# A change to a kernel

A Trainium2 kernel in raw Bass for eight cores. Each change is traced through the code before it is run; then its result is given, and at the end why.

## The inputs

From the reference program:

~~~python
kernel_name = 'mk_seq_postln_d1_jaxref_1024_d17573'
def setup_inputs(seed: int = 0):
    np.random.seed(seed)
    _w = jnp.asarray
    def _L0_attn_setup():
        import math
        import jax, jax.numpy as jnp
        import numpy as np
        DIM = 1024
        HID = 2048
        QKD = 128
        GSZ = 256
        NUM_BUCKETS = 32
        MAX_DIST = 128
        def _rel_pos_bias(rel_emb):
            pos = jnp.arange(GSZ)
            n = -(pos[None, :] - pos[:, None])
            nb = NUM_BUCKETS // 2
            ret = (n < 0).astype(jnp.int32) * nb
            n = jnp.abs(n)
            max_exact = nb // 2
            is_small = n < max_exact
            val_large = max_exact + (jnp.log(jnp.maximum(n, 1).astype(jnp.float32) / max_exact) / math.log(MAX_DIST / max_exact) * (nb - max_exact)).astype(jnp.int32)
            val_large = jnp.minimum(val_large, nb - 1)
            bucket = ret + jnp.where(is_small, n, val_large)
            return rel_emb[bucket, 0] * QKD ** 0.5
        key = jax.random.key(seed)
        ks = jax.random.split(key, 10)
        return {'x': jax.random.normal(ks[0], (4, 4096, DIM), dtype=jnp.float32), 'norm_g': jnp.ones((DIM,), jnp.float32), 'norm_b': jnp.zeros((DIM,), jnp.float32), 'W_h': 0.02 * jax.random.normal(ks[1], (DIM, HID * 2), jnp.float32), 'b_h': jnp.zeros((HID * 2,), jnp.float32), 'W_qk': 0.02 * jax.random.normal(ks[2], (DIM, QKD), jnp.float32), 'b_qk': jnp.zeros((QKD,), jnp.float32), 'qk_gamma': 1.0 + 0.02 * jax.random.normal(ks[3], (4, QKD), jnp.float32), 'qk_beta': jnp.zeros((4, QKD), jnp.float32), 'rel_emb': 0.02 * jax.random.normal(ks[4], (NUM_BUCKETS, 1), jnp.float32), 'W_o': 0.02 * jax.random.normal(ks[5], (HID, DIM), jnp.float32), 'b_o': jnp.zeros((DIM,), jnp.float32)}
    _L0_attn_in = _L0_attn_setup()
    def _L0_ffn_setup():
        import jax, jax.numpy as jnp
        import numpy as np
        HIDDEN = 1024
        INTER = 4096
        key = jax.random.key(seed)
        k1, k2, k3, k4, k5 = jax.random.split(key, 5)
        hidden_states = jax.random.normal(k1, (4, 2048, HIDDEN), dtype=jnp.float32)
        W1 = jax.random.normal(k2, (HIDDEN, INTER), dtype=jnp.float32) * (1.0 / np.sqrt(HIDDEN))
        b1 = jax.random.normal(k3, (INTER,), dtype=jnp.float32) * 0.02
        W2 = jax.random.normal(k4, (INTER, HIDDEN), dtype=jnp.float32) * (1.0 / np.sqrt(INTER))
        b2 = jax.random.normal(k5, (HIDDEN,), dtype=jnp.float32) * 0.02
        return {'hidden_states': hidden_states, 'W1': W1, 'b1': b1, 'W2': W2, 'b2': b2}
    _L0_ffn_in = _L0_ffn_setup()
    _d = {
        "L0_attn_x": _L0_attn_in["x"],
        "L0_attn_norm_g": _L0_attn_in["norm_g"],
        "L0_attn_norm_b": _L0_attn_in["norm_b"],
        "L0_attn_W_h": _L0_attn_in["W_h"],
        "L0_attn_b_h": _L0_attn_in["b_h"],
        "L0_attn_W_qk": _L0_attn_in["W_qk"],
        "L0_attn_b_qk": _L0_attn_in["b_qk"],
        "L0_attn_qk_gamma": _L0_attn_in["qk_gamma"],
        "L0_attn_qk_beta": _L0_attn_in["qk_beta"],
        "L0_attn_rel_emb": _L0_attn_in["rel_emb"],
        "L0_attn_W_o": _L0_attn_in["W_o"],
        "L0_attn_b_o": _L0_attn_in["b_o"],
        "L0_ffn_W1": _L0_ffn_in["W1"],
        "L0_ffn_b1": _L0_ffn_in["b1"],
        "L0_ffn_W2": _L0_ffn_in["W2"],
        "L0_ffn_b2": _L0_ffn_in["b2"],
    }
    _x0 = _d["L0_attn_x"]
    _d["L0_attn_x"] = jax.random.normal(jax.random.fold_in(jax.random.key(seed), 1), (8, 4096, 1024), dtype=_x0.dtype)
    del _x0
    return _d
~~~

## The kernel

This version passes the check below. Parts that the changes do not touch are left out, as marked.

~~~python
import numpy as np
import ml_dtypes
import concourse.bass as bass
import concourse.mybir as mybir
from concourse.bass_utils import run_bass_kernel_spmd
F32 = mybir.dt.float32
BF16 = mybir.dt.bfloat16
AF = mybir.ActivationFunctionType
ALU = mybir.AluOpType
DM = 1024
HID = 2048
QKD = 128
GSZ = 256
NTOK = 4096
NBUCK = 32
MAXD = 128
EPS = 1e-5
NT = 32
NB = 8
NU = 128
LAG = 8
ORDER = (6, 7, 0, 1, 2, 3, 4, 5)
def tok_tile(t):
    return 4 * ORDER[t // 4] + t % 4
P_NG, P_NB, P_BQK, P_QG, P_QB, P_BG, P_B1, P_N = 0, 8, 16, 17, 21, 25, 41, 73
def unit(u):
    if u < 32:
        return u % 8, u // 8
    return u // 4, u % 4
def v_bank(u):
    return (4, 5, 0, 1, 2, 3)[u % 6] if u < 12 else 4 + u % 2
def bias_slot(u):
    return (5, 5, 6, 6, 6, 7, 7, 7)[u] if u < 8 else u
def linkv_at(u):
    if u < 16:
        return ()
    if u < 24:
        return (2 * u - 32, 2 * u - 31)
    return (u - LAG,)
def t_slot(t):
    if t < 8:
        return (0, 0, 0, 1, 3, 4, 5, 6)[t]
    if t < 12:
        return (16, 19, 22, 25)[t - 8]
    return 16 * (t // 4) - 22 + 4 * (t % 4)
def stat_slot(t):
    return (9, 12, 18)[t - 8] if t < 11 else t_slot(t - 1)
def aff_slot(b):
    return 16 * b - 4
def qk_slot(b):
    return (10, 14)[b] if b < 2 else 16 * b
def lkt_slot(b):
    return (13, 17)[b] if b < 2 else 16 * b + 4
def pieces_before(t):
    return min(16, max(0, (t - 8) * 16 // 23))
def tiles_at(u):
    return [t for t in range(8) if t_slot(t) == u]
def block_at(slot_of, u):
    for b in range(NB):
        if slot_of(b) == u:
            return b
    return None
def build_program():
    nc = bass.Bass("TRN2", target_bir_lowering=False, dynamic_dma_scratch_size=4096)
    def din(name, shape, dtype=F32):
        return nc.dram_tensor(name, shape, dtype, kind="ExternalInput").ap()
    def dtmp(name, shape, dtype):
        return nc.dram_tensor(name, shape, dtype, kind="Internal").ap()
    x_h = din("x", [NTOK, DM])
    prm_h = din("prm", [128, P_N + 64])
    bv_h = din("bv", [128, HID])
    bo_h = din("bo", [128, DM])
    b2_h = din("b2", [128, DM])
    wv0_h = din("wv0", [4, 128, 1024])
    wv_h = din("wv", [3, 128, 4096])
    wg_h = din("wg", [4, 128, 4096])
    wqk_h = din("wqk", [128, 1024])
    wo_h = din("wo", [2, 128, 8192])
    w1_h = din("w1", [8, 128, 4096])
    w2_h = din("w2", [2, 128, 16384])
    rel_h = din("relt", [128, 512])
    out_h = nc.dram_tensor("out", [NTOK, DM], F32, kind="ExternalOutput").ap()
    v_sp = dtmp("v_sp", [NT, 128, HID], BF16)
    hd_sp = dtmp("hd_sp", [NB, 128, 1536], BF16)
    x2_sp = dtmp("x2_sp", [NTOK, DM], F32)
    x2b_sp = dtmp("x2b_sp", [NTOK, DM], BF16)
    w2_sp = dtmp("w2_sp", [2, 128, 16384], BF16)
    base = (nc.sbuf_base + 63) // 64 * 64
    def at(name, off, cols, dtype):
        return nc.alloc_sbuf_tensor_at(name, [128, cols], dtype, offset=base + off)
# ... lines 91 to 109 left out
    wvf = at("wvf", 98304, 4096, F32)
    vse = at("vse", 98304 + 16384, 4 * 2048, BF16)
    wqkf = at("wqkf", 135168 + 82944, 1024, F32)
    n0s = at("n0s", 16384, 8 * 1024, BF16)
    xs = at("xs", 32768, 8 * 1024, F32)
    wv = at("wvs", o, 4 * 4096, BF16)
    xt = at("xt", o + 32768, 3 * 1024, F32)
    n0 = at("n0", o + 45056, 2 * 1024, BF16)
# ... lines 118 to 140 left out
    for i in range(8):
        if i == 6:
            pb.append(nc.alloc_psum_tensor("pb6", [128, 1024], BF16))
        else:
            pb.append(nc.alloc_psum_tensor(f"pb{i}", [128, 512], F32))
    pT = pb[6]
    pT7 = pb[7][:, 0:256].bitcast(BF16)
    def sem(name):
        return nc.alloc_semaphore(name)
    def sems(name, n):
        return [nc.alloc_semaphore(f"{name}{i}") for i in range(n)]
    d_prm, d_rel, d_wqk, d_bo, d_b2 = (sem(n) for n in ("d_prm", "d_rel", "d_wqk", "d_bo", "d_b2"))
    d_xs = sems("d_xs", 8)
    d_x = sems("d_x", 3)
    d_wvf = sems("d_wvf", 4)
    d_wv = sems("d_wv", 4)
    d_bv = sems("d_bv", 4)
    d_wg = sems("d_wg", 4)
    d_wo = sems("d_wo", 2)
    d_T = sems("d_T", 2)
    d_vse = sem("d_vse")
    d_vst = sems("d_vst", 3)
    d_hst = sems("d_hst", 2)
    d_hr = sems("d_hr", 2)
    d_v = sems("d_v", 4)
    d_xr = sems("d_xr", 4)
    d_x2o = sems("d_x2o", 4)
    d_xbo = sems("d_xbo", 4)
    d_w1 = sems("d_w1", 8)
    d_w2p = sems("d_w2p", 8)
    d_w2 = sems("d_w2", 6)
    d_xfm = sems("d_xfm", 2)
    d_x2r = sems("d_x2r", 4)
    d_out = sems("d_out", 4)
    names = ("s_init s_initp s_zero s_wca s_wcq s_bn s_mv s_ve s_rs s_nm s_n0 s_T s_nfa s_nfd s_aff s_vmm s_vad s_vsi s_lkv s_qk s_qks "
             "s_lk s_hd s_lkT s_lkt "
             "s_lba s_lbd s_g s_gsi s_q s_gat s_sim s_sma s_att s_wo s_xb s_pre s_x2bf s_x2f s_x2b "
             "s_w1 s_h1 s_w2 s_pr3 s_no3").split()
    S = {n: sem(n) for n in names}
    def ring(t, n):
        return t % n, t // n
    def v_buffer(w):
        if w < 16:
            return vse[:, w * 512:(w + 1) * 512]
        i = ((w // 4 - 4) % 3) * 4 + w % 4
        return vst[:, i * 512:(i + 1) * 512]
    def v_stored(q):
        i, n = ring(q - 4, 3)
        return d_vst[i], 16 * (n + 1)
    def wt(eng, s, v):
        if v > 0:
            eng.wait_ge(S[s] if isinstance(s, str) else s, v)
    def bn_half(ve, src, k, h):
        c = (k % 4) * 12 + 6 * h
        wt(ve, "s_mv", k - 3)
        ve.bn_stats(bnst[:, c:c + 6], src[:, 512 * h:512 * h + 512]).then_inc(S["s_bn"], 1)
    def bn_whole(ve, k):
        c = (k % 4) * 12
        wt(ve, "s_bn", 2 * k + 2)
        if k < 2 * NT + 8:
            wt(ve, "s_nm", k - 7)
        else:
            wt(ve, "s_no3", 2 * (k - 2 * NT - 7))
        m = (k % 8) * 2
        ve.bn_aggr(mv[:, m:m + 2], bnst[:, c:c + 12]).then_inc(S["s_mv"], 1)
    def bn_stats(ve, src, k):
        bn_half(ve, src, k, 0)
        bn_half(ve, src, k, 1)
        bn_whole(ve, k)
    def add_eps(gp, k):
        j = k % 8
        wt(gp, "s_mv", k + 1)
        gp.tensor_scalar(veps[:, j:j + 1], mv[:, 2 * j + 1:2 * j + 2], EPS, None, ALU.add).then_inc(S["s_ve"], 1)
    def power(gp, k):
        j = k % 8
        wt(gp, "s_ve", k + 1)
        gp.tensor_tensor(rstd[:, j:j + 1], veps[:, j:j + 1], mhalf[:, 0:1], ALU.pow).then_inc(S["s_rs"], 1)
    def rs_chain(gp, k):
        add_eps(gp, k)
        power(gp, k)
    def shift(gp, k):
        j = k % 8
        wt(gp, "s_rs", k + 1)
        gp.tensor_scalar(nmr[:, j:j + 1], mv[:, 2 * j:2 * j + 1], rstd[:, j:j + 1], -1.0,
                         ALU.mult, ALU.mult).then_inc(S["s_nm"], 1)
    def nfm_tok(t, c):
        b, i = divmod(t, 4)
        o_ = b * 4096 + c * 512 + i * 128
        return nfm[:, o_:o_ + 128]
    def acts_share(t):
        return 4 if t < 3 else 5
    def columns_at(t, c):
        n = acts_share(t)
        return pT[:, c * 128:(c + 1) * 128] if c < n else pT7[:, (c - n) * 128:(c - n + 1) * 128]
    def x_tile(t):
        if t < 8:
            return xs[:, t * 1024:(t + 1) * 1024]
        i = (t - 8) % 3
        return xt[:, i * 1024:(i + 1) * 1024]
    def x_landed(eng, t):
        if t < 8:
            eng.wait_ge(d_xs[t], 16)
        else:
            i, n = ring(t - 8, 3)
            eng.wait_ge(d_x[i], 16 * (n + 1))
    def n0_tile(t):
        if t < 8:
            return n0s[:, t * 1024:(t + 1) * 1024]
        return n0[:, (t % 2) * 1024:(t % 2 + 1) * 1024]
    def emit_sync(sy):
        def load_x_first(t):
            sy.dma_start(out=x_tile(t), in_=x_h[t * 128:(t + 1) * 128, :]).then_inc(d_xs[t], 16)
        def load_bv(s):
            sy.dma_start(out=bv[:, s * 512:(s + 1) * 512],
                         in_=bv_h[:, s * 512:(s + 1) * 512]).then_inc(d_bv[s], 16)
        def load_wv_first(c):
            sy.dma_start(out=wvf[:, c * 1024:(c + 1) * 1024],
                         in_=wv0_h[c, :, :]).then_inc(d_wvf[c], 16)
        load_x_first(0)
        load_x_first(1)
        sy.dma_start(out=prm[:], in_=prm_h[:, :]).then_inc(d_prm, 16)
        load_wv_first(0)
        load_x_first(2)
        load_wv_first(1)
        load_x_first(3)
        load_wv_first(2)
        load_wv_first(3)
        load_x_first(4)
        load_x_first(5)
        load_x_first(6)
        load_bv(0)
        load_x_first(7)
        load_bv(1)
        sy.dma_start(out=wqkf[:], in_=wqk_h[:, :]).then_inc(d_wqk, 16)
        load_bv(2)
        load_bv(3)
        def load_x(t):
            i, n = ring(t - 8, 3)
            if t >= 11:
                wt(sy, "s_n0", t - 2)
            sy.dma_start(out=xt[:, i * 1024:(i + 1) * 1024], in_=x_h[t * 128:(t + 1) * 128, :]).then_inc(d_x[i], 16)
        def columns(t):
            wt(sy, "s_n0", t + 1)
            if t == 8:
                wt(sy, "s_T", 8)
            b, i = divmod(t, 4)
            dst = nfm[:, b * 4096:(b + 1) * 4096].rearrange("p (c t) -> p c t", c=8)[:, :, i * 128:(i + 1) * 128]
            sy.dma_start_transpose(out=dst, in_=n0_tile(t)).then_inc(d_T[t % 2], 16)
        def store_v(q):
            wt(sy, "s_vsi", 4 * q + 4)
            if q < 4:
                src, landed = vse[:, q * 2048:(q + 1) * 2048], d_vse
            else:
                i = (q - 4) % 3
                src, landed = vst[:, i * 2048:(i + 1) * 2048], d_vst[i]
            if q < 8:
                s, t0 = q // 2, (q % 2) * 4
                dst = bass.AP(v_sp.tensor, t0 * 128 * HID + s * 512, [[HID, 128], [128 * HID, 4], [1, 512]])
            else:
                dst = v_sp[q, :, :]
            sy.dma_start(out=dst, in_=src).then_inc(landed, 16)
        def store_h(b):
            i, n = ring(b, 2)
            wt(sy, "s_hd", b + 1)
            sy.dma_start(out=hd_sp[b, :, :], in_=hst[:, i * 1536:(i + 1) * 1536]).then_inc(d_hst[i], 16)
        wt(sy, "s_n0", 6)
        load_x(8)
        load_x(9)
        load_x(10)
        for u in range(0, NU + 6):
            for t in range(8, NT):
                if t_slot(t) == u:
                    columns(t)
                    if t + 3 < NT:
                        load_x(t + 3)
            if u == 12:
                sy.dma_start(out=biasT[:], in_=rel_h[:, :]).then_inc(d_rel, 16)
            if u >= 5 and (u - 5) % 4 == 0 and (u - 5) // 4 < NT:
                store_v((u - 5) // 4)
            for b in range(NB):
                if qk_slot(b) + 3 == u and b < 6:
                    store_h(b)
            if u == 119:
                for i in range(2):
                    wt(sy, d_T[i], 16 * 12)
                for t in range(4):
                    q = tok_tile(t)
                    sy.wait_ge(*v_stored(q))
                    sy.dma_start(out=vb[:, t * 2048:(t + 1) * 2048], in_=v_sp[q, :, :]).then_inc(d_v[t], 16)
        def load_xr(t):
            i, n = ring(t, 4)
            if n:
                wt(sy, d_x2o[i], 16 * n)
            sy.dma_start(out=xr[:, i * 1024:(i + 1) * 1024], in_=x_h[tok_tile(t) * 128:(tok_tile(t) + 1) * 128, :]).then_inc(d_xr[i], 16)
        def load_heads(b):
            i, n = ring(b, 2)
            wt(sy, d_hst[i], 16 * (ORDER[b] // 2 + 1))
            sy.dma_start(out=hring[:, i * 1536:(i + 1) * 1536], in_=hd_sp[ORDER[b], :, :]).then_inc(d_hr[i], 16)
        wt(sy, "s_vmm", NU)
        wt(sy, "s_vad", NU)
        wt(sy, "s_lkv", NU)
        for t in range(4):
            load_xr(t)
        sy.dma_start(out=bo[:], in_=bo_h[:, :]).then_inc(d_bo, 16)
        sy.dma_start(out=b2[:], in_=b2_h[:, :]).then_inc(d_b2, 16)
        wt(sy, d_vse, 16 * 4)
        for q in (29, 30, 31):
            sy.wait_ge(*v_stored(q))
        def store_x2(t):
            i, n = ring(t, 4)
            wt(sy, "s_x2b", t + 1)
            sy.dma_start(out=x2_sp[t * 128:(t + 1) * 128, :], in_=xr[:, i * 1024:(i + 1) * 1024]).then_inc(d_x2o[i], 16)
        def store_x2bf(t):
            i, n = ring(t, 4)
            wt(sy, "s_x2bf", t + 1)
            sy.dma_start(out=x2b_sp[t * 128:(t + 1) * 128, :],
                         in_=x2bf[:, i * 1024:(i + 1) * 1024]).then_inc(d_xbo[i], 16)
        def load_xfm(b):
            i, n = ring(b, 2)
            for k in range(4):
                wt(sy, d_xbo[k], 16 * (b + 1))
            sy.dma_start_transpose(out=xfm[:, i * 4096:(i + 1) * 4096].rearrange("p (c t) -> p c t", c=8),
                                   in_=x2b_sp[b * 512:(b + 1) * 512, :]).then_inc(d_xfm[i], 16)
        def load_w2(part, h, j):
            dst, lo, n = ((w2a, 0, 16), (w2b, 16, 8), (w2c, 24, 8))[part]
            c = lo * 512 + j * 2048
            wt(sy, d_w2p[4 * h + c // 4096], 16 * 4)
            sy.dma_start(out=dst[:, h * n * 512 + j * 2048:h * n * 512 + (j + 1) * 2048],
                         in_=w2_sp[h, :, c:c + 2048]).then_inc(d_w2[2 * part + h], 16)
        for b in range(NB):
# ... lines 371 to 374 left out
            if b + 1 < NB:
# ... lines 376 to 378 left out
                if b + 2 < NB:
                    load_heads(b + 2)
            else:
                wt(sy, "s_gat", 16 * NB)
                load_xfm(0)
            for t in range(4 * b, 4 * b + 4):
                store_x2bf(t)
                store_x2(t)
                if b == NB - 1 and t == 4 * b:
                    load_xfm(1)
                if b == NB - 1 and t < 4 * b + 3:
                    load_w2(0, 0, t % 4)
        rest = [(0, 0, 3), (2, 0, 0), (2, 0, 1), (1, 0, 0), (1, 0, 1)]
        rest += [(0, 1, 0), (0, 1, 1), (0, 1, 2), (0, 1, 3), (2, 1, 0), (2, 1, 1), (1, 1, 0), (1, 1, 1)]
        for n, (part, h, j) in enumerate(rest):
            wt(sy, "s_w1", 2 * n)
            if (part, h, j) == (1, 0, 0):
                wt(sy, "s_wo", 8 * NB)
            load_w2(part, h, j)
        for b in range(NB):
            for t in range(4 * b, 4 * b + 4):
                i = t % 4
                if b == 0:
                    wt(sy, d_x2o[i], 16 * 8)
                else:
                    wt(sy, d_out[i], 16 * b)
                sy.dma_start(out=xr[:, i * 1024:(i + 1) * 1024], in_=x2_sp[t * 128:(t + 1) * 128, :]).then_inc(d_x2r[i], 16)
            if b + 2 < NB:
                wt(sy, "s_w1", 32 * b + 32)
                load_xfm(b + 2)
            for t in range(4 * b, 4 * b + 4):
                i = t % 4
                r = tok_tile(t) * 128
                if t == NT - 1:
                    for h in range(2):
                        wt(sy, "s_no3", 2 * t + h + 1)
                        sy.dma_start(out=out_h[r:r + 128, h * 512:(h + 1) * 512],
                                     in_=xr[:, i * 1024 + h * 512:i * 1024 + (h + 1) * 512]).then_inc(d_out[i], 16)
                else:
                    wt(sy, "s_no3", 2 * t + 2)
                    sy.dma_start(out=out_h[r:r + 128, :], in_=xr[:, i * 1024:(i + 1) * 1024]).then_inc(d_out[i], 16)
        for i in range(4):
            wt(sy, d_out[i], 16 * (8 + i // 3))
    def emit_gpsimd(gp):
        gp.memset(mhalf[:], -0.5).then_inc(S["s_initp"], 1)
        def load_wv(s):
            for c in (0, 2048):
                gp.dma_start(out=wv[:, s * 4096 + c:s * 4096 + c + 2048],
                             in_=wv_h[s - 1, :, c:c + 2048]).then_inc(d_wv[s], 16)
        wt(gp, "s_initp", 1)
        def norm0(t):
            j = t % 8
            if t != 7:
                rs_chain(gp, t)
            x_landed(gp, t)
            shift(gp, t)
            if t == 6:
                add_eps(gp, t + 1)
            wt(gp, "s_nm", t + 1)
            if t >= 10:
                wt(gp, d_T[t % 2], 16 * ((t - 8) // 2))
            gp.tensor_scalar(n0_tile(t), x_tile(t), rstd[:, j:j + 1], nmr[:, j:j + 1],
                             ALU.mult, ALU.add).then_inc(S["s_n0"], 1)
            if t == 6:
                power(gp, t + 1)
        def head_lk(b):
            wt(gp, "s_qks", b + 1)
            wt(gp, "s_init", 1)
            wt(gp, "s_lkT", b)
            gp.tensor_scalar(lkfm[:], qkf[:], gs[:, 3:4], bs[:, 3:4], ALU.mult, ALU.add).then_inc(S["s_lk"], 1)
        def heads(b):
            i, n = ring(b, 2)
            if n:
                wt(gp, d_hst[i], 16 * n)
            for k, h in ((0, 0), (1, 2)):
                gp.tensor_scalar(hst[:, i * 1536 + k * 512:i * 1536 + (k + 1) * 512], qkf[:],
                                 gs[:, h:h + 1], bs[:, h:h + 1], ALU.mult, ALU.add)
            gp.tensor_scalar(hst[:, i * 1536 + 1024:i * 1536 + 1536], qkf[:],
                             gs[:, 1:2], bs[:, 1:2], ALU.mult, ALU.add).then_inc(S["s_hd"], 1)
        def load_wo(j, p):
            c = p * 1024
            gp.dma_start(out=wo[:, j * 8192 + c:j * 8192 + c + 1024],
                         in_=wo_h[j, :, c:c + 1024]).then_inc(d_wo[j], 16)
        for t in range(NT):
            norm0(t)
            if t == 3:
                load_wv(1)
            if t == 7:
                load_wv(2)
                load_wv(3)
            if t in (8, 9):
                head_lk(t - 8)
                heads(t - 8)
            if t % 4 == 1 and t >= 13:
                head_lk(t // 4 - 1)
                heads(t // 4 - 1)
            for k in range(pieces_before(t), pieces_before(t + 1)):
                j, c = k // 4, (k % 4) * 1024
                gp.dma_start(out=wg[:, j * 4096 + c:j * 4096 + c + 1024],
                             in_=wg_h[j, :, c:c + 1024]).then_inc(d_wg[j], 16)
        wt(gp, "s_wca", 8)
        for p in range(8):
            if p == 4:
                head_lk(7)
                heads(7)
            wt(gp, "s_vmm", 108 + 2 * p)
            load_wo(0, p)
        def load_w1(k, j):
            o_ = ORDER[k] * 4096 + j * 1024
            gp.dma_start(out=w1[:, o_:o_ + 1024], in_=w1_h[k, :, j * 1024:(j + 1) * 1024]).then_inc(d_w1[k], 16)
        def cast_w2(p):
            h, c = p // 16, (p % 16) * 1024
            gp.dma_start(out=w2_sp[h, :, c:c + 1024], in_=w2_h[h, :, c:c + 1024]).then_inc(d_w2p[p // 4], 16)
        for b in range(NB):
            for e in range(16):
                if b and e in (0, 4, 8, 12):
                    wt(gp, "s_g", 16 * b + e)
                    load_w1(b - 1, e // 4)
                if b == 0 and e < 8:
                    if e == 0:
                        wt(gp, "s_lkv", 16)
                        wt(gp, d_vse, 16 * 4)
                    wt(gp, "s_g", e)
                    load_wo(1, e)
                if e in ((10, 14), (2, 5, 7, 10, 14), ())[min(b, 1) + b // (NB - 1)]:
                    wt(gp, "s_g", 16 * b + e)
                    cast_w2((e - 10) // 4 if b == 0 else 5 * b - 3 + (2, 5, 7, 10, 14).index(e))
            for t in range(4 * b, 4 * b + 4):
                if b == NB - 1:
                    wt(gp, "s_g", 16 * NB)
                    load_w1(7, t % 4)
                rs_chain(gp, NT + t)
                i = t % 4
                if t >= 8:
                    wt(gp, "s_x2f", t - 7)
                shift(gp, NT + t)
                if t == 0:
                    gp.wait_ge(d_b2, 16)
                wt(gp, "s_x2f", t + 1)
                gp.tensor_tensor(xr[:, i * 1024:(i + 1) * 1024], xr[:, i * 1024:(i + 1) * 1024], b2[:],
                                 ALU.add).then_inc(S["s_x2b"], 1)
        for t in range(NT):
            rs_chain(gp, 2 * NT + t)
    def emit_tensor(te):
        def warm(n):
            wt(te, "s_zero", 1)
            for _ in range(n):
                te.matmul(pb[3][:], vst[:, 0:128], vst[:, 128:640], start=True, stop=True)
        def transposes(t):
            wt(te, "s_n0", t + 1)
            if t == 0:
                te.wait_ge(d_prm, 16)
            wt(te, "s_nfa", t)
            wt(te, "s_nfd", t)
            src = n0_tile(t)
            for c in range(8):
                mm = te.transpose(columns_at(t, c), src[:, c * 128:(c + 1) * 128], ident)
            mm.then_inc(S["s_T"], 1)
        def qk(b):
            wt(te, "s_wcq", 1)
            wt(te, "s_nfa", 8)
            wt(te, "s_nfd", 8)
            wt(te, "s_aff", b - 1)
            for c in range(8):
                o_ = b * 4096 + c * 512
                mm = te.matmul(pb[7][:], wqk[:, c * 128:(c + 1) * 128], nfm[:, o_:o_ + 512],
                               start=(c == 0), stop=(c == 7))
            mm.then_inc(S["s_qk"], 1)
        def lk_transpose(b):
            wt(te, "s_lk", b + 1)
            for i in range(4):
                mm = te.transpose(pT[:, i * 128:(i + 1) * 128], lkfm[:, i * 128:(i + 1) * 128], ident)
            mm.then_inc(S["s_lkT"], 1)
        def v_unit(u):
            t, s = unit(u)
            if t == 0:
                if s:
                    te.wait_ge(d_wv[s], 16 * 2)
            if s == 0:
                wt(te, "s_nfa", min(t + 1, 8))
                wt(te, "s_nfd", min(t + 1, 8))
                wt(te, "s_aff", t // 4 - 1)
            wt(te, "s_vad", max([p + 1 for p in range(u) if v_bank(p) == v_bank(u)], default=0))
            for c in range(8):
                if u == 0:
                    wt(te, "s_wca", c + 1)
                mm = te.matmul(pb[v_bank(u)][:], nfm_tok(t, c), wv[:, s * 4096 + c * 512:s * 4096 + (c + 1) * 512],
                               start=(c == 0), stop=(c == 7))
            mm.then_inc(S["s_vmm"], 1)
        def linkv_unit(w):
            t, s = unit(w)
            wt(te, "s_vsi", w + 1)
            wt(te, "s_lkt", t // 4 + 1)
            l_ = (t // 4 % 2) * 512 + (t % 4) * 128
            te.matmul(pb[s][:], lktm[:, l_:l_ + 128], v_buffer(w),
                      start=(t == 0), stop=(t == NT - 1)).then_inc(S["s_lkv"], 1)
        def sim(k):
            b, g = divmod(k, 2)
            if b < 2:
                wt(te, "s_hd", ORDER[b] + 1)
            else:
                wt(te, d_hr[b % 2], 16 * (b // 2))
            if k == 0:
                wt(te, "s_qks", 8)
            wt(te, "s_sma", k)
            o_ = (b % 2) * 1536
# ... lines 585 to 591 left out
        for u in range(NU):
            for t in tiles_at(u):
                for b in range(NB):
                    if lkt_slot(b) < u and (t == 0 or lkt_slot(b) >= t_slot(t - 1)):
                        wt(te, "s_lkt", b + 1)
                    if qk_slot(b) < u and (t == 0 or qk_slot(b) >= t_slot(t - 1)):
                        wt(te, "s_qks", b + 1)
                transposes(t)
                if t < 2:
# ... lines 601 to 614 left out
        def gate_mm(b, e):
            n = 16 * b + e
            if b == 0 and e % 4 == 0:
                te.wait_ge(d_wg[e // 4], 16 * 4)
            wt(te, "s_gsi", n - 1)
# ... lines 620 to 648 left out
        def wo_mm(t, h):
            b, i = divmod(t, 4)
            if t == 0:
                te.wait_ge(d_wo[h], 16 * 8)
            wt(te, "s_pre", 2 * t + h - 1)
            for k in range(16):
                if i == 0 and h == 0:
                    wt(te, "s_gat", 16 * b + k + 1)
                mm = te.matmul(pb[2 + h][:], gated[:, k * 512 + i * 128:k * 512 + (i + 1) * 128],
                               wo[:, h * 8192 + k * 512:h * 8192 + (k + 1) * 512], start=(k == 0), stop=(k == 15))
            mm.then_inc(S["s_wo"], 1)
        for b in range(NB):
            lag = 2 if b == 0 else 1
            for e in range(16):
                gate_mm(b, e)
                if b == 0 and e == 0:
                    for u in range(NU - LAG, NU):
                        linkv_unit(u)
# ... lines 667 to 670 left out
            for i in range(4):
                wo_mm(4 * b + i, 0)
                wo_mm(4 * b + i, 1)
                if i < 2 and b + 1 < NB:
                    sim(2 * b + 2 + i)
        for b in range(NB):
            wt(te, d_xfm[b % 2], 16 * (b // 2 + 1))
            for ci in range(32):
                n = 32 * b + ci
                if b == 0 and ci % 4 == 0:
                    te.wait_ge(d_w1[ci // 4], 16 * 4)
                if n < 2:
# ... lines 683 to 690 left out
            for i in range(4):
                t = 4 * b + i
                for h in range(2):
                    if t == 0:
                        wt(te, "s_gat", 16 * NB)
                        wt(te, "s_pre", 2 * NT)
                    wt(te, "s_pr3", 2 * (t - 2) + h + 1)
                    ps = pb[(i % 2) * 2 + h]
                    for ci in range(32):
                        if t == 0 and ci in (0, 16, 24):
                            part = (0, 16, 24).index(ci)
                            te.wait_ge(d_w2[2 * part + h], 16 * (4, 2, 2)[part])
                        if i == 0 and h == 0:
                            wt(te, "s_h1", 32 * b + ci + 1)
                        if ci < 16:
                            w_ = w2a[:, h * 8192 + ci * 512:h * 8192 + (ci + 1) * 512]
                        elif ci < 24:
                            w_ = w2b[:, h * 4096 + (ci - 16) * 512:h * 4096 + (ci - 15) * 512]
                        else:
                            w_ = w2c[:, h * 4096 + (ci - 24) * 512:h * 4096 + (ci - 23) * 512]
                        mm = te.matmul(ps[:], h1[:, ci * 512 + i * 128:ci * 512 + (i + 1) * 128], w_,
                                       start=(ci == 0), stop=(ci == 31))
                    mm.then_inc(S["s_w2"], 1)
    def emit_scalar(sc):
        sc.wait_ge(S["s_initp"], 1)
        sc.activation(mhalf[:, 1:2], mhalf[:, 0:1], AF.Silu)
        def cast_wv(c):
            sc.wait_ge(d_wvf[c // 2], 16)
            sc.copy(wv[:, c * 512:(c + 1) * 512], wvf[:, c * 512:(c + 1) * 512]).then_inc(S["s_wca"], 1)
        sc.wait_ge(d_prm, 16)
        def nfm_evict(t):
            wt(sc, "s_T", t + 1)
            for c in range(acts_share(t)):
                a = sc.activation(nfm_tok(t, c), columns_at(t, c), AF.Identity,
                                  bias=prm[:, P_NB + c:P_NB + c + 1], scale=prm[:, P_NG + c:P_NG + c + 1])
            a.then_inc(S["s_nfa"], 1)
        def v_silu(w):
            if w % 4 == 0 and w >= 28:
                sc.wait_ge(*v_stored(w // 4 - 3))
                wt(sc, "s_lkv", w - 8)
            wt(sc, "s_vad", w + 1)
            sc.activation(v_buffer(w), vtmp[:, (w % 3) * 512:(w % 3 + 1) * 512], AF.Silu).then_inc(S["s_vsi"], 1)
        for u in range(NU):
            for t in tiles_at(u):
                nfm_evict(t)
                for c in ((0, 1), (2, 3, 4, 5, 6, 7))[t] if t < 2 else ():
                    cast_wv(c)
            if u == 8:
                sc.wait_ge(d_wqk, 16)
                sc.copy(wqk[:], wqkf[:]).then_inc(S["s_wcq"], 1)
            if (b := block_at(qk_slot, u)) is not None:
                wt(sc, "s_qk", b + 1)
                wt(sc, "s_hd", b)
                sc.activation(qkf[:], pb[7][:], AF.Silu, bias=prm[:, P_BQK:P_BQK + 1]).then_inc(S["s_qks"], 1)
            for w in range(u + 1):
                if bias_slot(w) == u:
                    v_silu(w)
        def gate_silu(b, e):
            n = 16 * b + e
            wt(sc, "s_g", n + 1)
            wt(sc, "s_gat", n - 2)
            if n == 0:
                wt(sc, "s_vsi", NU)
            sc.activation(gate[:, (n % 3) * 512:(n % 3 + 1) * 512], pb[4 + n % 2][:], AF.Silu,
                          bias=prm[:, P_BG + e:P_BG + e + 1]).then_inc(S["s_gsi"], 1)
        def x2_f32(t):
            i, k = t % 4, (NT + t) % 8
            wt(sc, "s_nm", NT + t + 1)
            wt(sc, "s_x2bf", t + 1)
            sc.activation(xr[:, i * 1024:(i + 1) * 1024], xr[:, i * 1024:(i + 1) * 1024], AF.Identity,
                          bias=nmr[:, k:k + 1], scale=rstd[:, k:k + 1]).then_inc(S["s_x2f"], 1)
        for b in range(NB):
            for e in range(16):
                gate_silu(b, e)
                if b == 0 and e == 0:
                    wt(sc, "s_lkv", NU)
                    sc.wait_ge(*v_stored(30))
                    for s in range(2):
                        sc.copy(linkv[:, s * 512:(s + 1) * 512], pb[s][:]).then_inc(S["s_lba"], 1)
                if b and e == 2:
                    x2_f32(4 * b - 1)
            for i in range(4):
                if i:
                    x2_f32(4 * b + i - 1)
        for b in range(NB):
            for ci in range(32):
                n = 32 * b + ci
                if b == 0 and ci == 4:
                    x2_f32(NT - 1)
                wt(sc, "s_w1", n + 1)
                sc.activation(h1[:, ci * 512:(ci + 1) * 512], pb[4 + n % 2][:], AF.Relu,
                              bias=prm[:, P_B1 + ci:P_B1 + ci + 1]).then_inc(S["s_h1"], 1)
    def emit_vector(ve):
        def scale_heads():
            ve.wait_ge(d_prm, 16)
            for h, scl in ((0, 1.0 / GSZ), (1, 1.0 / NTOK), (2, 1.0), (3, 1.0)):
                ve.tensor_scalar(gs[:, h:h + 1], prm[:, P_QG + h:P_QG + h + 1], scl, None, ALU.mult)
                i_ = ve.tensor_scalar(bs[:, h:h + 1], prm[:, P_QB + h:P_QB + h + 1], scl, None, ALU.mult)
            i_.then_inc(S["s_init"], 1)
        def stats_a(t):
            x_landed(ve, t)
            bn_stats(ve, x_tile(t), t)
        def nfm_evict(t):
            wt(ve, "s_T", t + 1)
            for c in range(acts_share(t), 8):
                a = ve.tensor_scalar(nfm_tok(t, c), columns_at(t, c),
                                     prm[:, P_NG + c:P_NG + c + 1], prm[:, P_NB + c:P_NB + c + 1],
                                     ALU.mult, ALU.add)
            a.then_inc(S["s_nfd"], 1)
        def affine(b, half):
            for i in range(2):
                wt(ve, d_T[i], 16 * (2 * b - 2))
            for c in range(4 * half, 4 * half + 4):
                o_ = b * 4096 + c * 512
                a = ve.tensor_scalar(nfm[:, o_:o_ + 512], nfm[:, o_:o_ + 512],
                                     prm[:, P_NG + c:P_NG + c + 1], prm[:, P_NB + c:P_NB + c + 1],
                                     ALU.mult, ALU.add)
            if half:
                a.then_inc(S["s_aff"], 1)
        def attn(k):
            b, g = divmod(k, 2)
            wt(ve, "s_sim", k + 1)
            wt(ve, "s_att", k)
            if k == 0:
                wt(ve, "s_hd", 8)
                wt(ve, "s_init", 2)
            ve.tensor_tensor(sims[:], pb[7][:], biasT[:], ALU.add).then_inc(S["s_sma"], 1)
            wt(ve, "s_sma", k + 1)
            if b >= 2:
                wt(ve, "s_q", 16 * (b - 1))
            a_ = ((b + 1) % 2) * 1024 + g * 512
            ve.scalar_tensor_tensor(attnT[:, a_:a_ + 512], sims[:], 0.0, sims[:], ALU.max, ALU.mult).then_inc(S["s_att"], 1)
        def v_bias(w):
            t, s = unit(w)
            if t == 0:
                ve.wait_ge(d_bv[s], 16)
            wt(ve, "s_vmm", w + 1)
            wt(ve, "s_vsi", w - 2)
            ve.tensor_tensor(vtmp[:, (w % 3) * 512:(w % 3 + 1) * 512], pb[v_bank(w)][:],
                             bv[:, s * 512:(s + 1) * 512], ALU.add).then_inc(S["s_vad"], 1)
        ve.memset(vst[:, 0:640], 0.0).then_inc(S["s_zero"], 1)
        stats_a(0)
        stats_a(1)
        scale_heads()
        for u in range(NU):
            for t in tiles_at(u):
                nfm_evict(t)
                if t < 3:
                    stats_a(t + 2)
            if 1 <= u < 4:
                stats_a(u + 4)
            for t in range(8, NT):
                if stat_slot(t) == u:
                    stats_a(t)
            for b in range(2, NB):
                if u in (aff_slot(b), aff_slot(b) + 1):
                    affine(b, u - aff_slot(b))
            if u == 40:
                ve.wait_ge(d_rel, 16)
                ve.tensor_scalar(biasT[:], biasT[:], float(QKD) ** 0.5, None, ALU.mult).then_inc(S["s_init"], 1)
            if (b := block_at(lkt_slot, u)) is not None:
                wt(ve, "s_lkT", b + 1)
                if b >= 2:
                    wt(ve, "s_lkv", max(w for w in range(NU) if unit(w)[0] // 4 == b - 2) + 1)
                ve.tensor_copy(lktm[:, (b % 2) * 512:(b % 2 + 1) * 512], pT[:, 0:512]).then_inc(S["s_lkt"], 1)
            if u in (123, 126):
                attn((u - 123) // 3)
            for w in range(u + 1):
                if bias_slot(w) == u:
                    v_bias(w)
        def product(b, e):
            n = 16 * b + e
            wt(ve, "s_q", n + 1)
            wt(ve, "s_gsi", n + 1)
            ve.tensor_tensor(gated[:, e * 512:(e + 1) * 512], pb[n % 2][:],
                             gate[:, (n % 3) * 512:(n % 3 + 1) * 512], ALU.mult).then_inc(S["s_gat"], 1)
        def x_plus(t):
            i, n = ring(t, 4)
            if t == 0:
                ve.wait_ge(d_bo, 16)
            ve.wait_ge(d_xr[i], 16 * (n + 1))
            ve.scalar_tensor_tensor(xr[:, i * 1024:(i + 1) * 1024], xr[:, i * 1024:(i + 1) * 1024], 2.0, bo[:],
                                    ALU.mult, ALU.add).then_inc(S["s_xb"], 1)
        def pre2(t, h):
            i = t % 4
            o_ = i * 1024 + h * 512
            wt(ve, "s_wo", 2 * t + h + 1)
            wt(ve, "s_xb", t + 1)
            ve.tensor_tensor(xr[:, o_:o_ + 512], pb[2 + h][:], xr[:, o_:o_ + 512], ALU.add).then_inc(S["s_pre"], 1)
        def x2_bf16(t):
            i, k = t % 4, (NT + t) % 8
            wt(ve, "s_rs", NT + t + 1)
            if t >= 4:
                wt(ve, d_xbo[i], 16 * (t // 4))
            if t == 0:
                ve.wait_ge(*v_stored(31))
                ve.wait_ge(*v_stored(29))
            ve.tensor_scalar(x2bf[:, i * 1024:(i + 1) * 1024], xr[:, i * 1024:(i + 1) * 1024],
                             mv[:, 2 * k:2 * k + 1], rstd[:, k:k + 1], ALU.subtract, ALU.mult).then_inc(S["s_x2bf"], 1)
        for b in range(NB):
# ... lines 891 to 895 left out
            for e in range(16):
                if b and e == 0:
                    x2_bf16(4 * b - 1)
                product(b, e)
                if e >= 12:
                    x_plus(4 * b + e - 12)
            for i in range(4):
# ... lines 903 to 907 left out
                wt(ve, "s_pre", 2 * t + 2)
                bn_stats(ve, xr[:, i * 1024:(i + 1) * 1024], NT + t)
                if i < 2 and b + 1 < NB:
                    attn(2 * b + 2 + i)
        x2_bf16(NT - 1)
        for t in range(NT):
            i, n = ring(t, 4)
            for h in range(2):
# ... lines 916 to 921 left out
                wt(ve, "s_pr3", 2 * t + h + 1)
                bn_half(ve, xr[:, i * 1024:(i + 1) * 1024], 2 * NT + t, h)
            bn_whole(ve, 2 * NT + t)
            k = (2 * NT + t) % 8
            wt(ve, "s_rs", 2 * NT + t + 1)
            for h in range(2):
                o_ = i * 1024 + h * 512
# ... lines 929 to 932 left out
        def _(e):
            emit_sync(e)
        @block.gpsimd
        def _(e):
            emit_gpsimd(e)
        @block.tensor
        def _(e):
            emit_tensor(e)
        @block.scalar
        def _(e):
            emit_scalar(e)
        @block.vector
        def _(e):
            emit_vector(e)
    return nc
def _bucket(n):
    nb = NBUCK // 2
    exact = nb // 2
    ret = nb if n < 0 else 0
    a = abs(n)
    if a < exact:
        return ret + a
    num = np.log(np.float32(a) / np.float32(exact), dtype=np.float32)
    den = np.float32(np.log(MAXD / exact))
    return ret + min(exact + int(np.float32(num / den) * np.float32(nb - exact)), nb - 1)
def _rel_index():
    table = np.array([_bucket(n) for n in range(-255, 256)])
    p = np.arange(128)[:, None, None]
    c = np.arange(2)[None, :, None]
    i = np.arange(256)[None, None, :]
    return table[i - (128 * c + p) + 255].reshape(128, 512)
_PROG = []
def _chunked(w, cols):
    k, n = w.shape
    r = w.reshape(k // 128, 128, n // cols, cols).transpose(2, 1, 0, 3)
    return np.ascontiguousarray(r.reshape(n // cols, 128, (k // 128) * cols))
def kernel(**inputs):
# ... lines 970 to 984 left out
    base = {
        "prm": np.ascontiguousarray(prm),
        "bv": np.tile(bh[:HID], (128, 1)),
        "bo": np.tile(a["L0_attn_b_o"], (128, 1)),
        "b2": np.tile(a["L0_ffn_b2"], (128, 1)),
        "wv0": _chunked(wh[:, :512], 512).reshape(128, 4, 1024).transpose(1, 0, 2).copy(),
        "wv": _chunked(wh[:, 512:HID], 512),
        "wg": _chunked(wh[:, HID:], 512),
        "wqk": _chunked(a["L0_attn_W_qk"], 128)[0],
# ... lines 994 to 1003 left out
~~~

## The check

Each version is built for the chip and then run in the instruction-level simulator with its race detector on. The run must end, and the outputs must be finite and agree with the reference within bounds. A version can fail by a data race, a semaphore race, a deadlock, NaN or inf, wrong values, a read of memory that it has not written, or a refusal by the build. The simulator fills memory that was never written with NaN and refuses most reads of bytes that still belong to an earlier tile. The race detector takes semaphore waits and drains, with what follows from them, as order. Queue order serves between TensorE's matmuls and transposes, except in the row-tile case below; on another engine it does not order a compute instruction's write after an earlier compute instruction's read, whatever the distance. It also counts as data races, when nothing orders them, two engines on one PSUM bank and 32-partition quadrant, reads included; two matmuls from different row tiles of one tiling mode into one bank and quadrant; and two Pool instructions in which different Q7 cores both read or both write the same 16 partitions, the cores being counted from each operand's start partition. A wait on an engine's compute instruction covers its earlier compute instructions. Most reads of SBUF or PSUM bytes last written under another tensor's name are refused, padding included.

## Change 1, to the kernel above

~~~diff
--- before.py
+++ after.py
@@ -23,34 +23,40 @@
 def tok_tile(t):
     return 4 * ORDER[t // 4] + t % 4
 P_NG, P_NB, P_BQK, P_QG, P_QB, P_BG, P_B1, P_N = 0, 8, 16, 17, 21, 25, 41, 73
+FIRST = ((0, 0), (1, 0), (2, 0), (3, 0), (0, 1), (1, 1), (4, 0), (2, 1),
+         (3, 1), (4, 1), (5, 0), (5, 1), (6, 0), (6, 1), (7, 0), (7, 1))
 def unit(u):
+    if u < 16:
+        return FIRST[u]
     if u < 32:
         return u % 8, u // 8
     return u // 4, u % 4
 def v_bank(u):
     return (4, 5, 0, 1, 2, 3)[u % 6] if u < 12 else 4 + u % 2
 def bias_slot(u):
-    return (5, 5, 6, 6, 6, 7, 7, 7)[u] if u < 8 else u
+    return (0, 2, 2, 4, 5, 5)[u] if u < 6 else u
 def linkv_at(u):
-    if u < 16:
+    if u < 18:
         return ()
+    if u < 22:
+        return (3 * u - 54, 3 * u - 53, 3 * u - 52)
     if u < 24:
         return (2 * u - 32, 2 * u - 31)
     return (u - LAG,)
 def t_slot(t):
     if t < 8:
-        return (0, 0, 0, 1, 3, 4, 5, 6)[t]
+        return (0, 0, 0, 2, 4, 8, 10, 12)[t]
     if t < 12:
         return (16, 19, 22, 25)[t - 8]
     return 16 * (t // 4) - 22 + 4 * (t % 4)
 def stat_slot(t):
-    return (9, 12, 18)[t - 8] if t < 11 else t_slot(t - 1)
+    return (4, 6, 7, 9, 11, 18)[t - 5] if t < 11 else t_slot(t - 1)
 def aff_slot(b):
     return 16 * b - 4
 def qk_slot(b):
-    return (10, 14)[b] if b < 2 else 16 * b
+    return (13, 14)[b] if b < 2 else 16 * b
 def lkt_slot(b):
-    return (13, 17)[b] if b < 2 else 16 * b + 4
+    return (15, 17)[b] if b < 2 else 16 * b + 4
 def pieces_before(t):
     return min(16, max(0, (t - 8) * 16 // 23))
 def tiles_at(u):
@@ -181,7 +187,9 @@
         return t % n, t // n
     def v_buffer(w):
         if w < 16:
-            return vse[:, w * 512:(w + 1) * 512]
+            t, s = unit(w)
+            c = s * 8 + t
+            return vse[:, c * 512:(c + 1) * 512]
         i = ((w // 4 - 4) % 3) * 4 + w % 4
         return vst[:, i * 512:(i + 1) * 512]
     def v_stored(q):
@@ -266,14 +274,13 @@
         load_wv_first(2)
         load_wv_first(3)
         load_x_first(4)
+        load_bv(0)
+        wt(sy, "s_n0", 4)
+        load_bv(1)
         load_x_first(5)
         load_x_first(6)
-        load_bv(0)
         load_x_first(7)
-        load_bv(1)
         sy.dma_start(out=wqkf[:], in_=wqk_h[:, :]).then_inc(d_wqk, 16)
-        load_bv(2)
-        load_bv(3)
         def load_x(t):
             i, n = ring(t - 8, 3)
             if t >= 11:
@@ -287,7 +294,7 @@
             dst = nfm[:, b * 4096:(b + 1) * 4096].rearrange("p (c t) -> p c t", c=8)[:, :, i * 128:(i + 1) * 128]
             sy.dma_start_transpose(out=dst, in_=n0_tile(t)).then_inc(d_T[t % 2], 16)
         def store_v(q):
-            wt(sy, "s_vsi", 4 * q + 4)
+            wt(sy, "s_vsi", (4, 15, 9, 16)[q] if q < 4 else 4 * q + 4)
             if q < 4:
                 src, landed = vse[:, q * 2048:(q + 1) * 2048], d_vse
             else:
@@ -307,6 +314,8 @@
         load_x(8)
         load_x(9)
         load_x(10)
+        load_bv(2)
+        load_bv(3)
         for u in range(0, NU + 6):
             for t in range(8, NT):
                 if t_slot(t) == u:
@@ -315,7 +324,10 @@
                         load_x(t + 3)
             if u == 12:
                 sy.dma_start(out=biasT[:], in_=rel_h[:, :]).then_inc(d_rel, 16)
-            if u >= 5 and (u - 5) % 4 == 0 and (u - 5) // 4 < NT:
+            for q in range(4):
+                if u == (5, 16, 10, 17)[q]:
+                    store_v(q)
+            if u >= 21 and (u - 5) % 4 == 0 and (u - 5) // 4 < NT:
                 store_v((u - 5) // 4)
             for b in range(NB):
                 if qk_slot(b) + 3 == u and b < 6:
@@ -421,26 +433,21 @@
             wt(sy, d_out[i], 16 * (8 + i // 3))
     def emit_gpsimd(gp):
         gp.memset(mhalf[:], -0.5).then_inc(S["s_initp"], 1)
-        def load_wv(s):
-            for c in (0, 2048):
-                gp.dma_start(out=wv[:, s * 4096 + c:s * 4096 + c + 2048],
-                             in_=wv_h[s - 1, :, c:c + 2048]).then_inc(d_wv[s], 16)
+        def load_wv(s, half):
+            c = half * 2048
+            gp.dma_start(out=wv[:, s * 4096 + c:s * 4096 + c + 2048],
+                         in_=wv_h[s - 1, :, c:c + 2048]).then_inc(d_wv[s], 16)
         wt(gp, "s_initp", 1)
         def norm0(t):
             j = t % 8
-            if t != 7:
-                rs_chain(gp, t)
+            rs_chain(gp, t)
             x_landed(gp, t)
             shift(gp, t)
-            if t == 6:
-                add_eps(gp, t + 1)
             wt(gp, "s_nm", t + 1)
             if t >= 10:
                 wt(gp, d_T[t % 2], 16 * ((t - 8) // 2))
             gp.tensor_scalar(n0_tile(t), x_tile(t), rstd[:, j:j + 1], nmr[:, j:j + 1],
                              ALU.mult, ALU.add).then_inc(S["s_n0"], 1)
-            if t == 6:
-                power(gp, t + 1)
         def head_lk(b):
             wt(gp, "s_qks", b + 1)
             wt(gp, "s_init", 1)
@@ -461,14 +468,14 @@
                          in_=wo_h[j, :, c:c + 1024]).then_inc(d_wo[j], 16)
         for t in range(NT):
             norm0(t)
-            if t == 3:
-                load_wv(1)
-            if t == 7:
-                load_wv(2)
-                load_wv(3)
-            if t in (8, 9):
-                head_lk(t - 8)
-                heads(t - 8)
+            if t in (1, 2, 5, 6):
+                load_wv(1 + t // 4, 1 - t % 2)
+            if t == 9:
+                for b in range(2):
+                    head_lk(b)
+                    heads(b)
+                for half in range(2):
+                    load_wv(3, half)
             if t % 4 == 1 and t >= 13:
                 head_lk(t // 4 - 1)
                 heads(t // 4 - 1)
@@ -539,6 +546,7 @@
             wt(te, "s_nfa", 8)
             wt(te, "s_nfd", 8)
             wt(te, "s_aff", b - 1)
+            wt(te, "s_qks", b)
             for c in range(8):
                 o_ = b * 4096 + c * 512
                 mm = te.matmul(pb[7][:], wqk[:, c * 128:(c + 1) * 128], nfm[:, o_:o_ + 512],
@@ -546,6 +554,7 @@
             mm.then_inc(S["s_qk"], 1)
         def lk_transpose(b):
             wt(te, "s_lk", b + 1)
+            wt(te, "s_lkt", b)
             for i in range(4):
                 mm = te.transpose(pT[:, i * 128:(i + 1) * 128], lkfm[:, i * 128:(i + 1) * 128], ident)
             mm.then_inc(S["s_lkT"], 1)
@@ -735,7 +744,7 @@
                 nfm_evict(t)
                 for c in ((0, 1), (2, 3, 4, 5, 6, 7))[t] if t < 2 else ():
                     cast_wv(c)
-            if u == 8:
+            if u == 10:
                 sc.wait_ge(d_wqk, 16)
                 sc.copy(wqk[:], wqkf[:]).then_inc(S["s_wcq"], 1)
             if (b := block_at(qk_slot, u)) is not None:
@@ -837,9 +846,7 @@
                 nfm_evict(t)
                 if t < 3:
                     stats_a(t + 2)
-            if 1 <= u < 4:
-                stats_a(u + 4)
-            for t in range(8, NT):
+            for t in range(5, NT):
                 if stat_slot(t) == u:
                     stats_a(t)
             for b in range(2, NB):
~~~

### Trace

1. Hunks in order.
- `FIRST`/`unit`: new order of V units 0..15.
- Slot tables: `bias_slot`, `linkv_at`, `t_slot`, `stat_slot`, `qk_slot`, `lkt_slot` move work between slots (banks 0-5 by `v_bank`, pb6, pb7).
- `v_buffer`: vse column is now s*8+t.
- Sync: bv pieces 1, 2 and 3 move, and a wait `s_n0`>=4 is added before bv(1) and x5.
- `store_v`: thresholds (4,15,9,16), issued at slots 5, 16, 10, 17.
- Pool: `load_wv` by halves; the early `add_eps`/`power` of tile 7 goes; heads 0 and 1 and wv(3) sit after `norm0(9)`.
- Tensor: `qk` waits `s_qks`>=b, `lk_transpose` waits `s_lkt`>=b.
- Scalar: the wqk cast moves to slot 10.
- Vector: stats 5..7 come from the table.

2. Is `FIRST` a permutation? s=0 tiles 0..7 are at u=0,1,2,3,6,10,12,14. s=1 tiles are at 4,5,7,8,9,11,13,15. Each pair occurs once, and u>=16 gives s=2 and 3 as before. Every s=1 unit follows the s=0 unit of its tile, so the `s_nfa`/`s_nfd` waits made only for s==0 also cover it. (4,1) at u=9 follows (4,0) at u=6.

3. Is a tile's nfm ready by slot order? Transposes: tiles 0,1,2 in slot 0, 3 in slot 2, 4 in 4, 5 in 8, 6 in 10, 7 in 12. First uses are u=0,1,2,3,6,10,12,14, each no earlier than its transpose. Statistics: 2,3,4 in slot 0, 5 in slot 4 (tile 5 needed at 8), 6 in slot 6 (at 10), 7 in slot 7 (at 12), 8 in slot 9 (at 16), 9 in slot 11, 10 in slot 18. All come before the evict that needs them.

4. Can the new sync wait close a cycle? `wt(sy, "s_n0", 4)` needs tiles 0..3, whose x loads and x4 are already issued. Vector in slot 0 touches only x up to 4. Slot 2 evicts tile 3 and needs n0 4, not x5. Vector's first need of x5 is slot 4. bv(1) is wanted by `v_bias(4)` in slot 5. The wait before x8 needs n0 6, and x5 was issued before it. bv(2) and bv(3) precede the slot loop and serve units 16 and 24. No cycle.

5. Bias and silu slots: unit 0 in slot 0; 1,2 in slot 2; 3 in 4; 4,5 in 5; then w. `range(u + 1)` includes each. `v_bias(3)` waits `s_vsi`>=1, given by silu 0 in slot 0. Units 0..5 hold six distinct banks 4,5,0,1,2,3; unit 6 waits `s_vad`>=1. No bank is overwritten before its read. The warm matmuls target bank 3, whose first unit is 5; the printed start of that branch is `if t < 2`, with its end left out.

6. vse layout: store q covers columns 4q..4q+3. q=0 is s0 t0-3, units 0..3, threshold 4. q=1 is s0 t4-7, units 6,10,12,14, threshold 15. q=2 is s1 t0-3, units 4,5,7,8, threshold 9. q=3 is s1 t4-7, units 9,11,13,15, threshold 16. The destination `s, t0 = q // 2, (q % 2) * 4` agrees. `d_vse` is waited only at 64, the full count of four DMAs. q=4 starts at slot 21, so none is lost or doubled.

7. `linkv_at`: slots 18..21 give 0..11, 22 gives 12,13, 23 gives 14,15, 24 gives 16. Complete. Does linkv 0 overwrite bank 0 while Vector still reads unit 8? Unit 14 waits `s_vad`>=13 in slot 14, which covers units 8..11, all of banks 0..3. Starts: w=0 bank 0, w=4 bank 1, w=16 bank 2, w=24 bank 3, each the first of its bank, one group per bank. `s_vsi`>=w+1 matches the silu order. `wt(gp, "s_lkv", 16)` still means every linkv reader of vse is done.

8. wv loads: t=1 gives (1,0), t=2 (1,1), t=5 (2,0), t=6 (2,1), t=9 both halves of 3. Each semaphore gets 32, and the reader waits 32 at u=4, 16, 24. For wv(3), Pool must pass t=9 before unit 24. `norm0(9)` needs stats 9 in Vector slot 11, fine.

9. Head chain on the new slots. qk(0) in 13 waits `s_wcq` (slot 10) and evicts 8 (slot 12). Scalar writes qkf in slot 13, `s_qks`=1. qk(1) in slot 14 waits that, so pb7 is free. Scalar in slot 14 waits `s_hd`>=1: Pool does head_lk(0) then heads(0) before head_lk(1), so it is met. Then head_lk(1) needs `s_qks` 2 and `s_lkT` 1. The left-out tensor loop is taken to place `lk_transpose` at `lkt_slot`, as the `s_lkt` guard beside it suggests; it needs `s_lk`=1, already given. Vector copies lktm in 15. lk_transpose(1) in 17 waits `s_lk` 2 and `s_lkt` 1, so pb6 is not written during the copy. linkv in 18 waits `s_lkt`>=1, met by slot 17. No cycle.

10. Sync around it: slot 16 columns(8) waits `s_n0` 9 and `s_T` 8; store_v(1) waits `s_vsi` 15; store_h(0) waits `s_hd` 1; slot 17 store_v(3), then store_h(1) waits `s_hd` 2. Pool `norm0(10)` waits `d_T[0]`>=16, posted from slot 16. None depends on a later sync instruction.

11. Pool ring reuse after removing the early tile 7 chain: `rs_chain(7)` waits `s_mv` 8, `power` waits `s_ve` 8, `shift` waits `s_rs` 8. rstd[0] is rewritten for k=8, and a Pool write after a Pool read needs a wait: waits on later Pool instructions (`s_ve`, `s_rs`, `s_nm` of k=1..7) cover the read by `norm0(0)`. The matching nmr reuse closes the same way.

12. The first wg piece goes out at t=9, `pieces_before(9)`=0 and (10)=1, after head_lk(0) has waited `s_qks` 1, which implies all eight transposes and evicts. Buffers reused: for w=28, silu waits `v_stored(4)` and `s_lkv` 20, and linkv 19 is in slot 27. vst[0:640] of the warm matmuls is overwritten by silu 16 and 17 only after `s_vad` 17, behind the PE reads. The lktm copy of b=2 waits `s_lkv` 28, linkv 27 in slot 35, before slot 36.

13. Weighing: no fault was found. The riskiest new access is qk(1) writing pb7 before lk_transpose(0) has run, closed by `wt(te, "s_qks", b)`; next is linkv into banks 0..3, closed by the `s_vad` wait of unit 14. What remains is the left-out slot loop of the tensor engine. The forecast is a pass.

Verdict before the run: it passes the check (chance of passing: 88 in 100).

### Result

The version passed the check. It also gave the right result on a Trainium2 chip.

## Why change 1 passed

A near version failed with a data race:

~~~text
PsumBankConflict: PSUM bank conflict (core 0): PE WRITE(pb6) and the earlier DVE READ(pb6) both use PSUM bank 6, partitions 0-31, and nothing orders them: the earlier instruction is DVE instruction #82 and engine PE is only synchronized with DVE instructions through #81.
Prior Instruction I-13131 : DVE TensorCopy out=[dt.bfloat16@lktm_69_set:[[1024, 128], [1, 512]]] in=[dt.bfloat16@pb6_set:[[1024, 128], [1, 512]]]  update:S[s_lkt]++1
[cut]
~~~

From that version to this one:

~~~diff
--- before.py
+++ after.py
@@ -555,4 +555,5 @@
         def lk_transpose(b):
             wt(te, "s_lk", b + 1)
+            wt(te, "s_lkt", b)
             for i in range(4):
                 mm = te.transpose(pT[:, i * 128:(i + 1) * 128], lkfm[:, i * 128:(i + 1) * 128], ident)
~~~

The tightest place is PSUM bank 6. `lk_transpose(1)` writes `pT` in slot 17, and Vector's `tensor_copy` of the first block reads `pT[:, 0:512]` into `lktm`. The change moves that copy from slot 13 to 15 through `lkt_slot`.

In the starting kernel `lk_transpose` had no wait on `s_lkt` of its own, but earlier waits covered the copy. `linkv_at(16)` gave units 0 and 1, and `linkv_unit(0)` waits `s_lkt` 1, one slot before the transpose. The change starts linkv in slot 18, so that wait now comes too late. There was also an indirect cover: `v_unit(16)` uses bank 4, so it waits `s_vad` 15. `v_bias(14)` gives that, and it came after the slot 13 copy. Now the copy follows `v_bias(14)` and precedes `v_bias(15)`, so the `s_vad` wait stops just short of it. `v_unit(17)` would wait `s_vad` 16, which is likely too late for the transpose.

`wt(te, "s_lkt", b)` supplies the order: for b = 1 it waits for the first copy's increment. Without it, the near version failed on PE WRITE(pb6) against a DVE TensorCopy that increments `s_lkt`, with PE synchronized through #81 and the copy being #82. That fits `v_bias(14)` directly before the copy; the block number is likely, as the message does not name it. The rule that two engines on one bank and quadrant need order comes from the check and from the Trainium skill's PSUM page.

The trace in hindsight. The forecast was right. Step 9 decided it: "lk_transpose(1) in 17 waits `s_lk` 2 and `s_lkt` 1, so pb6 is not written during the copy" names the line whose absence failed in the near version. It did not see that the `s_lkt` wait of `linkv_unit(0)` in slot 16 and `s_vad` 15 had both covered the copy before the move.

Step 1 is incomplete in "bv pieces 1, 2 and 3 move": `load_bv(0)` moves too, from after `load_x_first(6)` to after `load_x_first(4)`.

Step 3 is false in "All come before the evict that needs them": `nfm_evict` runs only for tiles 0..7, and tiles 8..10 go through `columns(t)` in slots 16, 19 and 22.

Steps 5, 9 and 13 rest partly on the left-out tensor loop. The pass settles that doubt for the checker, and the chip run gave the right result. Step 13 ranked pb7 above pb6; the near run shows only the pb6 hazard, and removing the `s_qks` wait was not run.

To carry over. When a slot table moves a PSUM read on one engine, recount which existing wait of the next writer covered that read; an indirect count such as `s_vad` can fall one instruction short, and a wait on the reader's own semaphore, such as that of `linkv_unit(0)`, can move behind the writer, so look for a direct wait at the writer itself.
